# Attention stage re-pipelined: one-bank score tiles, a four-deep transpose ring, and a later schedule for the value and output steps

A Trainium2 kernel in raw Bass, reviewed for correctness before it was run.

## The reference

~~~python
import numpy as np
import jax
import jax.numpy as jnp
def _softmax(x, axis=-1):
    return jax.nn.softmax(x, axis=axis)
def _gelu(x):
    return jax.nn.gelu(x, approximate=True)
def _silu(x):
    return jax.nn.silu(x)
def _sigmoid(x):
    return jax.nn.sigmoid(x)
def _layernorm(x, axis=-1, eps=1e-05):
    m = jnp.mean(x, axis=axis, keepdims=True)
    v = jnp.var(x, axis=axis, keepdims=True)
    return (x - m) / jnp.sqrt(v + eps)
def _scatter_add(tgt, idx, src, axis=0):
    return tgt.at[idx].add(src)
def _segment_sum(src, seg, n):
    return jax.ops.segment_sum(src, seg, n)
kernel_name = 'mk_adj_resnorm_d1_adj_r2_11efc2'
def setup_inputs(seed: int=0):
    np.random.seed(seed)
    _w = jnp.asarray
    def _rec_inputs():
        import jax
        import jax.numpy as jnp
        _gk = jax.random.key(seed)
        x = -0.0005207 + 1.001 * jax.random.normal(jax.random.fold_in(_gk, 1), (4096, 256), jnp.float32)
        _w = (1.0 + jnp.arange(4096, dtype=jnp.float32)) ** (-0.5)
        _w = _w / _w.mean()
        _pij = jnp.clip(0.00195312 * _w[:, None] * _w[None, :], 0.0, 1.0)
        _a = jax.random.uniform(jax.random.fold_in(_gk, 2), (4096, 4096)) < _pij
        _af = _a.astype(jnp.float32)
        adj = _af
        return (x, adj)
    x, adj = _rec_inputs()
    def _L0_gnn_setup():
        import jax, jax.numpy as jnp
        import numpy as np
        N = 2048
        INPUT_DIM = 256
        KEY_DIM = 64
        OUT_DIM = 256
        N_HEADS = 8
        def _xavier_normal(key, shape, gain):
            fan_in, fan_out = (shape[-2], shape[-1])
            std = gain * (2.0 / (fan_in + fan_out)) ** 0.5
            return jax.random.normal(key, shape, dtype=jnp.float32) * std
        key = jax.random.key(seed)
        kx, ka, kk, kq, kv, ko = jax.random.split(key, 6)
        gain = 2.0 ** 0.5
        node_matrix = jax.random.normal(kx, (N, INPUT_DIM), dtype=jnp.float32)
        adjacency_matrix = jax.random.randint(ka, (N, N), 0, 2).astype(jnp.float32)
        Wks = _xavier_normal(kk, (N_HEADS, INPUT_DIM, KEY_DIM), gain)
        Wqs = _xavier_normal(kq, (N_HEADS, INPUT_DIM, KEY_DIM), gain)
        Wvs = _xavier_normal(kv, (N_HEADS, INPUT_DIM, KEY_DIM), gain)
        Wo = _xavier_normal(ko, (N_HEADS, KEY_DIM, OUT_DIM), gain)
        return {'node_matrix': node_matrix, 'adjacency_matrix': adjacency_matrix, 'Wks': Wks, 'Wqs': Wqs, 'Wvs': Wvs, 'Wo': Wo}
    _L0_gnn_all = _L0_gnn_setup()
    _L0_gnn_in = {k: v for k, v in _L0_gnn_all.items() if k in ('Wks', 'Wqs', 'Wvs', 'Wo')}
    del _L0_gnn_all
    return {'x': x, 'adj': adj, 'L0_gnn_Wks': _L0_gnn_in['Wks'], 'L0_gnn_Wqs': _L0_gnn_in['Wqs'], 'L0_gnn_Wvs': _L0_gnn_in['Wvs'], 'L0_gnn_Wo': _L0_gnn_in['Wo']}
def reference(x, adj, L0_gnn_Wks, L0_gnn_Wqs, L0_gnn_Wvs, L0_gnn_Wo):
    import jax
    import jax.numpy as jnp
    def _L0_gnn_ref(node_matrix, adjacency_matrix, Wks, Wqs, Wvs, Wo):
        import jax, jax.numpy as jnp
        import numpy as np
        N = 2048
        INPUT_DIM = 256
        KEY_DIM = 64
        OUT_DIM = 256
        N_HEADS = 8
        def _xavier_normal(key, shape, gain):
            fan_in, fan_out = (shape[-2], shape[-1])
            std = gain * (2.0 / (fan_in + fan_out)) ** 0.5
            return jax.random.normal(key, shape, dtype=jnp.float32) * std
        n = adjacency_matrix.shape[0]
        adj = jnp.maximum(adjacency_matrix, jnp.eye(n, dtype=adjacency_matrix.dtype))
        keys = jnp.einsum('nj,hjk->hnk', node_matrix, Wks)
        queries = jnp.einsum('nj,hjk->hnk', node_matrix, Wqs)
        values = jnp.einsum('nj,hjk->hnk', node_matrix, Wvs)
        key_dim = Wks.shape[-1]
        atts = jnp.einsum('hqk,hmk->hqm', queries, keys) / key_dim ** 0.5
        atts = atts - 1e+16 * (1.0 - adj)[None, :, :]
        atts = jax.nn.softmax(atts, axis=-1)
        return jnp.einsum('hqm,hmk,hko->qo', atts, values, Wo)
    x = _layernorm(x + _L0_gnn_ref(x, adj, L0_gnn_Wks, L0_gnn_Wqs, L0_gnn_Wvs, L0_gnn_Wo), axis=-1)
    return x
_drawn_inputs = setup_inputs
def setup_inputs(seed=0):
    import zlib
    import numpy as np
    out = dict(_drawn_inputs(seed))
    spreads = {}
    factors = {}
    for name, (base, spread) in spreads.items():
        noise = np.random.default_rng([zlib.crc32(name.encode()), seed]).standard_normal(out[name].shape)
        drawn = base * np.exp(spread * noise) if base else spread * noise
        out[name] = jnp.asarray(drawn.astype(out[name].dtype))
    for name, factor in factors.items():
        out[name] = (out[name] * factor).astype(out[name].dtype)
    return out
~~~

## The kernel before

This version passed the check below.

~~~python
from contextlib import ExitStack
import concourse.bass as bass
from concourse import mybir
ALU = mybir.AluOpType
ACT = mybir.ActivationFunctionType
AX = mybir.AxisListType
F32 = mybir.dt.float32
F32R = mybir.dt.float32r
BF16 = mybir.dt.bfloat16
P = 128
BANK = 512
BIG = 1e16
EPS = 1e-5
def due(n):
    return not isinstance(n, int) or n > 0
def projections(nc, x, wk, wq, wv, q_scr, k_scr, v_scr, vb_scr):
    N, D = x.shape
    H, _, DK = wk.shape
    CD = D // P
    CB = BANK // P
    CHUNKS = N // BANK
    PAIRS = H // 2
    TILES = 2 * PAIRS
    RING = 4
    with ExitStack() as ctx:
        def sb(name, shape, dt=F32):
            return ctx.enter_context(nc.sbuf_tensor(name, shape, dt))
        def sem(name):
            return ctx.enter_context(nc.semaphore(name))
        ident = sb("p_ident", [P, P])
        w_sb = [sb("wk_sb", [P, CD, H * DK]), sb("wq_sb", [P, CD, H * DK])]
        wv_sb = sb("wv_sb", [P, CD, H * DK])
        xin = [sb(f"xin{u}", [P, CB, D]) for u in range(2)]
        xT = [sb(f"xT{u}", [P, CD, BANK]) for u in range(2)]
        high = [sb(f"high{s}", [P, BANK], F32R) for s in range(RING)]
        low = [sb(f"low{s}", [P, BANK], F32R) for s in range(RING)]
        v_hl = [sb(f"v_hl{u}", [P, H, CB, 2, DK], F32R) for u in range(2)]
        v_bf = [sb(f"v_bf{u}", [P, H, CB, DK], BF16) for u in range(2)]
        ps_x = [ctx.enter_context(nc.psum_tensor(f"ps_x{c}", [P, BANK], F32)) for c in range(CD)]
        ps_p = [ctx.enter_context(nc.psum_tensor(f"ps_p{s}", [P, BANK], F32)) for s in range(4)]
        ps_v = [ctx.enter_context(nc.psum_tensor(f"ps_v{s}", [P, BANK], F32)) for s in range(2)]
        weights_in = sem("weights_in")
        x_in = [sem(f"x_in{u}") for u in range(2)]
        ident_zero = sem("p_ident_zero")
        ident_done = sem("p_ident_done")
        x_turned = sem("x_turned")
        xT_act = sem("xT_act")
        xT_dve = sem("xT_dve")
        projected = sem("projected")
        high_done = sem("high_done")
        low_done = sem("low_done")
        stored = [sem(f"stored{s}") for s in range(RING)]
        v_made = sem("v_made")
        v_high = sem("v_high")
        v_low = sem("v_low")
        v_stored = [sem(f"v_stored{u}") for u in range(2)]
        block = ctx.enter_context(nc.Block())
        @block.gpsimd
        def _(pool):
            nc.gpsimd.memset(ident[:], 0.0).then_inc(ident_zero, 1)
            pool.wait_ge(ident_zero, 1)
            nc.gpsimd.affine_select(out=ident[:], in_=ident[:], compare_op=ALU.not_equal, fill=1.0,
                                    base=0, pattern=[[-1, P]], channel_multiplier=1).then_inc(ident_done, 1)
            xd = x.rearrange("(n b p) d -> n p b d", p=P, b=CB)
            for u in range(2):
                pool.dma_start(xin[u][:], xd[u]).then_inc(x_in[u], 16)
            with pool.Fori(1, CHUNKS // 2) as r:
                for u in range(2):
                    pool.wait_ge(x_turned, 2 * r + (u - 1))
                    pool.dma_start(xin[u][:], xd[2 * r + u]).then_inc(x_in[u], 16)
        @block.sync
        def _(sp):
            for w, t in ((wk, w_sb[0]), (wq, w_sb[1]), (wv, wv_sb)):
                for c in range(CD):
                    sp.dma_start(t[:, c, :].rearrange("p (h k) -> p h k", h=H),
                                 w[:, c * P:(c + 1) * P, :].rearrange("h p k -> p h k")).then_inc(weights_in, 16)
            def chunk(r, u):
                n = 2 * r + u
                for t in range(TILES):
                    s, pair, scr = t % RING, t // 2, (k_scr, q_scr)[t % 2]
                    sp.wait_ge(high_done, n * TILES + (t + 1))
                    for hh in range(2):
                        sp.dma_start(scr[2 * pair + hh, 0, :, bass.ts(n, BANK)],
                                     high[s][hh * DK:(hh + 1) * DK, :].bitcast(F32)).then_inc(stored[s], 16)
                    sp.wait_ge(low_done, n * TILES + (t + 1))
                    for hh in range(2):
                        sp.dma_start(scr[2 * pair + hh, 1, :, bass.ts(n, BANK)],
                                     low[s][hh * DK:(hh + 1) * DK, :].bitcast(F32)).then_inc(stored[s], 16)
                sp.wait_ge(v_high, n * CB + CB)
                sp.wait_ge(v_low, n * CB + CB)
                sp.dma_start(v_scr[:, :, bass.ts(n, CB), :].rearrange("h p b k -> p h b k"),
                             v_hl[u][:].rearrange("p h b s k -> p h b (s k)").bitcast(F32)).then_inc(v_stored[u], 16)
                sp.dma_start(vb_scr[:, :, bass.ts(n, CB), :].rearrange("h p b k -> p h b k"),
                             v_bf[u][:]).then_inc(v_stored[u], 16)
            with sp.Fori(0, CHUNKS // 2) as r:
                chunk(r, 0)
                chunk(r, 1)
            for u in range(2):
                sp.wait_ge(v_stored[u], 32 * (CHUNKS // 2))
            for s in range(RING):
                sp.wait_ge(stored[s], 64 * CHUNKS * TILES // RING)
        @block.tensor
        def _(pe):
            pe.wait_ge(ident_done, 1)
            def chunk(r, u, first):
                n = 2 * r + u
                pe.wait_ge(x_in[u], 16 * r + 16)
                if not first:
                    pe.wait_ge(xT_act, n)
                    pe.wait_ge(xT_dve, n)
                for c in range(CD):
                    for b in range(CB):
                        last = nc.tensor.transpose(ps_x[c][:, b * P:(b + 1) * P],
                                                   xin[u][:, b, c * P:(c + 1) * P], ident[:])
                last.then_inc(x_turned, 1)
                if first:
                    pe.wait_ge(weights_in, 16 * 3 * CD)
                pe.wait_ge(xT_act, n + 1)
                pe.wait_ge(xT_dve, n + 1)
                for t in range(TILES):
                    w = w_sb[t % 2]
                    pair = t // 2
                    if not first or t >= 4:
                        pe.wait_ge(low_done, n * TILES + (t - 3))
                    for c in range(CD):
                        last = nc.tensor.matmul(ps_p[t % 4][:], w[:, c, pair * P:(pair + 1) * P],
                                                xT[u][:, c, :], start=(c == 0), stop=(c == CD - 1))
                    last.then_inc(projected, 1)
                for b in range(CB):
                    if not first or b >= 2:
                        pe.wait_ge(v_high, n * CB + (b - 1))
                        pe.wait_ge(v_low, n * CB + (b - 1))
                    for c in range(CD):
                        last = nc.tensor.matmul(ps_v[b % 2][:], xT[u][:, c, b * P:(b + 1) * P],
                                                wv_sb[:, c, :], start=(c == 0), stop=(c == CD - 1))
                    last.then_inc(v_made, 1)
            chunk(0, 0, True)
            chunk(0, 1, False)
            with pe.Fori(1, CHUNKS // 2) as r:
                chunk(r, 0, False)
                chunk(r, 1, False)
        def heads(bank):
            return bank[:].rearrange("p (h k) -> p h k", h=H)
        @block.scalar
        def _(act):
            def chunk(r, u, first):
                n = 2 * r + u
                act.wait_ge(x_turned, n + 1)
                if not first:
                    act.wait_ge(v_made, (n - 1) * CB)
                nc.scalar.copy(xT[u][:, 0, :], ps_x[0][:]).then_inc(xT_act, 1)
                for t in range(TILES):
                    act.wait_ge(projected, n * TILES + (t + 1))
                    if not first or t >= RING:
                        act.wait_ge(stored[t % RING], 64 * ((TILES // RING) * n + t // RING))
                    nc.scalar.activation(high[t % RING][:], ps_p[t % 4][:], ACT.Copy,
                                         scale=(1.0, -(DK ** -0.5))[t % 2]).then_inc(high_done, 1)
                if due(r):
                    act.wait_ge(v_stored[u], 32 * r)
                for b in range(CB):
                    act.wait_ge(v_made, n * CB + (b + 1))
                    nc.scalar.copy(v_hl[u][:, :, b, 0, :], heads(ps_v[b % 2]))
                    nc.scalar.copy(v_bf[u][:, :, b, :], heads(ps_v[b % 2])).then_inc(v_high, 1)
            chunk(0, 0, True)
            chunk(0, 1, False)
            with act.Fori(1, CHUNKS // 2) as r:
                chunk(r, 0, False)
                chunk(r, 1, False)
        @block.vector
        def _(dve):
            def chunk(r, u, first):
                n = 2 * r + u
                dve.wait_ge(x_turned, n + 1)
                if not first:
                    dve.wait_ge(v_made, (n - 1) * CB)
                nc.vector.tensor_copy(xT[u][:, 1, :], ps_x[1][:]).then_inc(xT_dve, 1)
                for t in range(TILES):
                    dve.wait_ge(high_done, n * TILES + (t + 1))
                    if not first or t >= RING:
                        dve.wait_ge(stored[t % RING], 64 * ((TILES // RING) * n + t // RING))
                    nc.vector.scalar_tensor_tensor(out=low[t % RING][:], in0=ps_p[t % 4][:],
                                                   scalar=(1.0, -(DK ** -0.5))[t % 2],
                                                   in1=high[t % RING][:].bitcast(F32),
                                                   op0=ALU.mult, op1=ALU.subtract).then_inc(low_done, 1)
                for b in range(CB):
                    dve.wait_ge(v_high, n * CB + (b + 1))
                    nc.vector.tensor_tensor(v_hl[u][:, :, b, 1, :], heads(ps_v[b % 2]),
                                            v_hl[u][:, :, b, 0, :].bitcast(F32), ALU.subtract).then_inc(v_low, 1)
            chunk(0, 0, True)
            chunk(0, 1, False)
            with dve.Fori(1, CHUNKS // 2) as r:
                chunk(r, 0, False)
                chunk(r, 1, False)
def attention(nc, adj, wo, q_scr, k_scr, v_scr, vb_scr, y_scr):
    H, _, DK, N = k_scr.shape
    O = wo.shape[2]
    QB = 2
    G = QB * P
    GROUPS = N // G
    PAIRS = H // 2
    ROUNDS = PAIRS * GROUPS
    S_W = 2 * BANK
    S_ROW = N // S_W
    S_UNIT = QB * S_ROW
    STEPS = N // (2 * P)
    RS = 2 * STEPS
    LAG = STEPS + 3
    TRING = 4
    DIAG = 5
    TILES = 2 * S_UNIT
    WO_AT = LAG + 2 + STEPS - RS
    DRAIN = WO_AT + STEPS + 2
    with ExitStack() as ctx:
        def sb(name, shape, dt=F32):
            return ctx.enter_context(nc.sbuf_tensor(name, shape, dt))
        def sem(name):
            return ctx.enter_context(nc.semaphore(name))
        ident = sb("ident", [P, P])
        k_sb = [sb(f"k_sb{h}", [P, N], F32R) for h in range(2)]
        v_sb = [sb(f"v_sb{h}", [P, N // P, 2 * DK], F32R) for h in range(2)]
        vb_sb = [sb(f"vb_sb{h}", [P, N // P, DK], BF16) for h in range(2)]
        q_hl = [sb(f"q_hl{h}", [P, G], F32R) for h in range(2)]
        q_lh = [sb(f"q_lh{h}", [P, G], F32R) for h in range(2)]
        off_diag = sb("off_diag", [P, P])
        own = sb("own", [P, P])
        kept = sb("kept", [P, P])
        stage = [sb(f"stage{b}", [P, N]) for b in range(QB)]
        mask = [sb(f"mask{b}", [P, N], BF16) for b in range(QB)]
        row = [[sb(f"row{h}{b}", [P, N]) for b in range(QB)] for h in range(2)]
        high = [sb(f"high_w{s}", [P, 2, G], F32R) for s in range(TRING)]
        low = [sb(f"low_w{s}", [P, 2, G], BF16) for s in range(TRING)]
        wo_sb = sb("wo_sb", [P, H, O])
        ext = sb("ext", [P, 2, QB, S_ROW])
        nmax = sb("nmax", [P, 2, QB])
        sums = sb("sums", [P, 2, QB, S_ROW])
        rsum = sb("rsum", [P, 2, QB])
        rinv = sb("rinv", [P, 2, QB])
        o_sb = [sb(f"o_sb{h}", [P, G]) for h in range(2)]
        y_a = sb("y_a", [P, QB, O])
        y_ab = sb("y_ab", [P, QB, O])
        ps_s = [ctx.enter_context(nc.psum_tensor(f"ps_s{s}", [P, S_W], F32)) for s in range(2)]
        ps_t = [ctx.enter_context(nc.psum_tensor(f"ps_t{s}", [P, 2, G], F32)) for s in range(2)]
        ps_oy = [ctx.enter_context(nc.psum_tensor(f"ps_oy{h}", [P, QB, O], F32)) for h in range(2)]
        dve_held = sem("dve_held")
        pool_held = sem("pool_held")
        ident_zero = sem("ident_zero")
        ident_done = sem("ident_done")
        wo_in = sem("wo_in")
        k_in = [sem(f"k_in{h}") for h in range(2)]
        v_in = [sem(f"v_in{h}") for h in range(2)]
        q_in = [sem(f"q_in{h}") for h in range(2)]
        adj_in = [sem(f"adj_in{b}") for b in range(QB)]
        diag_done = sem("diag_done")
        mask_ready = sem("mask_ready")
        scored = sem("scored")
        masked = sem("masked")
        nmax_ready = sem("nmax_ready")
        exp_done = sem("exp_done")
        t_made = sem("t_made")
        high_done = sem("high_w_done")
        low_done = sem("low_w_done")
        pv_done = sem("pv_done")
        o_copied = sem("o_copied")
        y_made = sem("y_made")
        sum_done = sem("sum_done")
        inv_done = sem("inv_done")
        ya_done = sem("ya_done")
        y_ready = sem("y_ready")
        y_stored = sem("y_stored")
        block = ctx.enter_context(nc.Block())
        adj_rows = adj.rearrange("(g b p) n -> g b p n", b=QB, p=P)
        @block.sync
        def _(sp):
            def load_adj(g, b):
                sp.dma_start(stage[b][:], adj_rows[g, b]).then_inc(adj_in[b], 16)
            def load_q(p, g, h):
                src = q_scr[2 * p + h, :, :, bass.ts(g, G)]
                sp.dma_start(q_hl[h][:].bitcast(F32), src.rearrange("s k n -> (s k) n")).then_inc(q_in[h], 16)
                for s in range(2):
                    sp.dma_start(q_lh[h][s * DK:(s + 1) * DK, :].bitcast(F32), src[1 - s]).then_inc(q_in[h], 16)
            def load_k(p, h):
                sp.dma_start(k_sb[h][:].bitcast(F32), k_scr[2 * p + h].rearrange("s k n -> (s k) n")).then_inc(k_in[h], 16)
            def load_v(p, h):
                sp.dma_start(v_sb[h][:].bitcast(F32), v_scr[2 * p + h]).then_inc(v_in[h], 16)
                sp.dma_start(vb_sb[h][:], vb_scr[2 * p + h]).then_inc(v_in[h], 16)
            def ahead(i, p, g, new_v=False, new_k=False):
                for b in range(QB):
                    sp.wait_ge(mask_ready, QB * i + b + 1)
                    load_adj(g, b)
                for h in range(2):
                    if new_v:
                        sp.wait_ge(pv_done, RS * i - (1 - h) * STEPS)
                        load_v(p, h)
                    sp.wait_ge(scored, TILES * i + (h + 1) * S_UNIT)
                    load_q(p, g, h)
                    if new_k:
                        load_k(p, h)
            load_q(0, 0, 0)
            load_k(0, 0)
            for b in range(QB):
                load_adj(0, b)
            load_q(0, 0, 1)
            load_k(0, 1)
            for h in range(2):
                load_v(0, h)
            for h in range(2):
                sp.dma_start(wo_sb[h * DK:(h + 1) * DK], wo.rearrange("h k o -> k h o")).then_inc(wo_in, 16)
            with sp.Fori(0, GROUPS - 1) as g:
                ahead(g, 0, g + 1)
            with sp.Fori(1, PAIRS) as p:
                ahead(p * GROUPS - 1, p, 0, new_k=True)
                ahead(p * GROUPS, p, 1, new_v=True)
                with sp.Fori(1, GROUPS - 1) as g:
                    ahead(p * GROUPS + g, p, g + 1)
        @block.gpsimd
        def _(pool):
            nc.gpsimd.memset(ident[:], 0.0).then_inc(ident_zero, 1)
            pool.wait_ge(ident_zero, 1)
            nc.gpsimd.affine_select(out=ident[:], in_=ident[:], compare_op=ALU.not_equal, fill=1.0,
                                    base=0, pattern=[[-1, P]], channel_multiplier=1).then_inc(ident_done, 1)
            pool.wait_ge(ident_done, 1)
            nc.gpsimd.tensor_scalar(off_diag[:], ident[:], -1.0, 1.0, ALU.mult, ALU.add).then_inc(ident_done, 1)
            pool.wait_ge(ident_done, 2)
            def make_mask(n, g, b):
                pool.wait_ge(adj_in[b], 16 * n + 16)
                diag = stage[b][:, bass.ds(g * G + b * P, P)]
                done = DIAG * (QB * n + b)
                nc.gpsimd.tensor_copy(own[:], diag).then_inc(diag_done, 1)
                nc.gpsimd.tensor_tensor(kept[:], diag, off_diag[:], ALU.mult).then_inc(diag_done, 1)
                pool.wait_ge(diag_done, done + 2)
                pool.sem_inc(pool_held, 1)
                nc.gpsimd.tensor_scalar(own[:], own[:], 1.0, None, ALU.max).then_inc(diag_done, 1)
                pool.wait_ge(diag_done, done + 3)
                nc.gpsimd.tensor_tensor(own[:], own[:], ident[:], ALU.mult).then_inc(diag_done, 1)
                pool.wait_ge(diag_done, done + 4)
                pool.sem_inc(pool_held, 1)
                nc.gpsimd.tensor_tensor(diag, kept[:], own[:], ALU.add).then_inc(diag_done, 1)
                pool.wait_ge(diag_done, done + DIAG)
                read = S_UNIT * (2 * n - 1) + (b + 1) * S_ROW
                if due(read) and due(n):
                    pool.wait_ge(masked, read)
                pool.sem_inc(pool_held, 1)
                nc.gpsimd.tensor_scalar(mask[b][:], stage[b][:], -1.0, -BIG, ALU.add, ALU.mult)\
                    .then_inc(mask_ready, 1)
            def store_y(n):
                pool.wait_ge(y_ready, QB * n + QB)
                pool.dma_start(y_scr[n].rearrange("b p o -> p b o"), y_ab[:]).then_inc(y_stored, 16)
            for b in range(QB):
                make_mask(0, 0, b)
            for b in range(QB):
                make_mask(1, 1, b)
            with pool.Fori(2, ROUNDS) as n:
                store_y(n - 2)
                g = n % GROUPS
                for b in range(QB):
                    make_mask(n, g, b)
            store_y(ROUNDS - 2)
            store_y(ROUNDS - 1)
            pool.wait_ge(y_stored, 16 * ROUNDS)
        @block.tensor
        def _(pe):
            pe.wait_ge(ident_done, 1)
            def scores(i, s):
                h, j = s // STEPS, s % STEPS
                b, c = j // (STEPS // QB), j % (STEPS // QB)
                m = s // 2
                if j == 0:
                    pe.wait_ge(q_in[h], 48 * i + 48)
                    pe.wait_ge(k_in[h], 16 * (i // GROUPS) + 16)
                if s % 2 == 0 and due(TILES * i + m - 1):
                    pe.wait_ge(masked, TILES * i + (m - 1))
                out = ps_s[m % 2][:, (s % 2) * BANK:(s % 2 + 1) * BANK]
                keys = k_sb[h][:, c * BANK:(c + 1) * BANK]
                nc.tensor.matmul(out, q_hl[h][:, b * P:(b + 1) * P], keys, start=True, stop=False)
                last = nc.tensor.matmul(out, q_lh[h][:, b * P:(b + 1) * P], keys, start=False, stop=True)
                if s % 2 == 1:
                    last.then_inc(scored, 1)
            def turn(i, t):
                h, j = t // STEPS, t % STEPS
                c = j // (STEPS // S_ROW)
                if j % (STEPS // S_ROW) == 0:
                    pe.wait_ge(exp_done, TILES * i + (h * S_UNIT + S_ROW + c + 1))
                if due(RS * i + t - 1):
                    pe.wait_ge(low_done, RS * i + (t - 1))
                for k in range(2):
                    for b in range(QB):
                        last = nc.tensor.transpose(ps_t[t % 2][:, k, b * P:(b + 1) * P],
                                                   row[h][b][:, (2 * j + k) * P:(2 * j + k + 1) * P], ident[:])
                last.then_inc(t_made, 1)
            def times_v(i, t):
                h, j = t // STEPS, t % STEPS
                if j == 0:
                    pe.wait_ge(v_in[h], 32 * (i // GROUPS) + 32)
                    if due(i):
                        pe.wait_ge((ya_done, y_ready)[h], QB * i)
                pe.wait_ge(high_done, RS * i + (t + 1))
                for k in range(2):
                    nc.tensor.matmul(ps_oy[h][:, 0, :], v_sb[h][:, 2 * j + k, :], high[t % TRING][:, k, :],
                                     start=(j == 0 and k == 0), stop=False)
                if j % 2 == 1:
                    pe.wait_ge(low_done, RS * i + (t + 1))
                    for u in (t - 1, t):
                        for k in range(2):
                            last = nc.tensor.matmul(ps_oy[h][k * DK:(k + 1) * DK, 0, :],
                                                    vb_sb[h][:, 2 * (u % STEPS) + k, :], low[u % TRING][:, k, :],
                                                    start=False, stop=(j == STEPS - 1 and u == t))
                    last.then_inc(pv_done, 2)
            def times_wo(i, h):
                pe.wait_ge(o_copied, 2 * i + h + 1)
                for b in range(QB):
                    last = nc.tensor.matmul(ps_oy[h][:, b, :], o_sb[h][:, b * P:(b + 1) * P],
                                            wo_sb[:, bass.ds(2 * (i // GROUPS) + h, 1), :].rearrange("p a o -> p (a o)"),
                                            start=True, stop=True)
                last.then_inc(y_made, 1)
            def steps(i, n, scoring=True):
                for s in range(n):
                    if scoring:
                        scores(i, s)
                    for part, lag in ((turn, LAG), (times_v, LAG + 1)):
                        if s >= lag and scoring:
                            part(i, s - lag)
                        elif s < lag and due(i):
                            part(i - 1, s - lag + RS)
                    for h in range(2):
                        if s == WO_AT + h * STEPS and due(i):
                            times_wo(i - 1, h)
            pe.wait_ge(wo_in, 32)
            steps(0, RS)
            steps(1, RS)
            with pe.Fori(2, ROUNDS) as i:
                steps(i, RS)
            steps(ROUNDS, DRAIN, scoring=False)
        @block.scalar
        def _(act):
            def exp_tile(i, h, b, c):
                if c == 0:
                    act.wait_ge(nmax_ready, 2 * QB * i + (h * QB + b + 1))
                tile = row[h][b][:, c * S_W:(c + 1) * S_W]
                nc.scalar.activation(tile, tile, ACT.Exp, bias=nmax[:, h, b:b + 1], scale=-1.0,
                                     accum_out=sums[:, h, b, c:c + 1]).then_inc(exp_done, 1)
            def high_part(i, t):
                act.wait_ge(t_made, RS * i + t + 1)
                if due(RS * i + t + 1 - TRING):
                    act.wait_ge(pv_done, RS * i + (t + 1 - TRING))
                nc.scalar.copy(high[t % TRING][:], ps_t[t % 2][:]).then_inc(high_done, 1)
            def copy_o(i, h):
                act.wait_ge(pv_done, RS * i + (h + 1) * STEPS)
                nc.scalar.copy(o_sb[h][:], ps_oy[h][:, 0, :]).then_inc(o_copied, 1)
            def scale_y(i):
                act.wait_ge(inv_done, 2 * i + 1)
                if due(i):
                    act.wait_ge(y_ready, QB * i)
                act.wait_ge(y_made, 2 * i + 1)
                for b in range(QB):
                    nc.scalar.activation(y_a[:, b, :], ps_oy[0][:, b, :], ACT.Copy,
                                         scale=rinv[:, 0, b:b + 1]).then_inc(ya_done, 1)
            def steps(i, n, scoring=True):
                for s in range(n):
                    if s >= LAG and scoring:
                        high_part(i, s - LAG)
                    elif s < LAG and due(i):
                        high_part(i - 1, s - LAG + RS)
                    for h in range(2):
                        if s == WO_AT - 1 + h * STEPS and due(i):
                            copy_o(i - 1, h)
                    if s == WO_AT + 1 and due(i):
                        scale_y(i - 1)
                    for u in range(2 * QB):
                        for c in range(S_ROW):
                            at = (u + 1) * (STEPS // QB) + 2 * c
                            if at == s and scoring:
                                exp_tile(i, u // QB, u % QB, c)
                            elif at == s + RS and due(i):
                                exp_tile(i - 1, u // QB, u % QB, c)
            steps(0, RS)
            steps(1, RS)
            with act.Fori(2, ROUNDS) as i:
                steps(i, RS)
            steps(ROUNDS, DRAIN, scoring=False)
        @block.vector
        def _(dve):
            def mask_tile(i, m):
                h, b, c = m // S_UNIT, m // S_ROW % QB, m % S_ROW
                if c == 0 and h == 0:
                    dve.wait_ge(mask_ready, QB * i + (b + 1))
                if due(i):
                    dve.wait_ge(t_made, RS * i + (h * STEPS + (c + 1) * (STEPS // S_ROW) - RS))
                dve.wait_ge(scored, TILES * i + (m + 1))
                dve.sem_inc(dve_held, 1)
                nc.vector.tensor_tensor_reduce(row[h][b][:, c * S_W:(c + 1) * S_W], ps_s[m % 2][:],
                                               mask[b][:, c * S_W:(c + 1) * S_W], 1.0, 3e38,
                                               ALU.add, ALU.min, ext[:, h, b, c:c + 1]).then_inc(masked, 1)
                if c == S_ROW - 1:
                    dve.wait_ge(masked, TILES * i + (m + 1))
                    nc.vector.tensor_reduce(nmax[:, h, b:b + 1], ext[:, h, b, :], AX.X, ALU.min)\
                        .then_inc(nmax_ready, 1)
            def low_part(i, t):
                dve.wait_ge(high_done, RS * i + (t + 1))
                nc.vector.tensor_tensor(low[t % TRING][:], ps_t[t % 2][:], high[t % TRING][:].bitcast(F32),
                                        ALU.subtract).then_inc(low_done, 1)
            def invert_sums(i, h):
                dve.wait_ge(o_copied, 2 * i + (h + 1))
                nc.vector.tensor_reduce(rsum[:, h, :], sums[:, h, :, :], AX.X, ALU.add).then_inc(sum_done, 1)
                dve.wait_ge(sum_done, 2 * i + (h + 1))
                nc.vector.reciprocal(rinv[:, h, :], rsum[:, h, :]).then_inc(inv_done, 1)
            def add_y(i):
                dve.wait_ge(inv_done, 2 * i + 2)
                dve.wait_ge(ya_done, QB * i + QB)
                if due(i):
                    dve.wait_ge(y_stored, 16 * i)
                dve.wait_ge(y_made, 2 * i + 2)
                for b in range(QB):
                    nc.vector.scalar_tensor_tensor(out=y_ab[:, b, :], in0=ps_oy[1][:, b, :],
                                                   scalar=rinv[:, 1, b:b + 1], in1=y_a[:, b, :],
                                                   op0=ALU.mult, op1=ALU.add).then_inc(y_ready, 1)
            def steps(i, n, scoring=True):
                for s in range(n):
                    if s >= LAG and scoring:
                        low_part(i, s - LAG)
                    elif s < LAG and due(i):
                        low_part(i - 1, s - LAG + RS)
                    if scoring and s % 2 == 1:
                        mask_tile(i, s // 2)
                    for h in range(2):
                        if s == WO_AT + h * STEPS and due(i):
                            invert_sums(i - 1, h)
                    if s == WO_AT + 1 + STEPS and due(i):
                        add_y(i - 1)
            steps(0, RS)
            steps(1, RS)
            with dve.Fori(2, ROUNDS) as i:
                steps(i, RS)
            steps(ROUNDS, DRAIN, scoring=False)
def residual_norm(nc, x, y_scr, out):
    N, D = x.shape
    ROUNDS, QB = y_scr.shape[:2]
    GROUPS = N // (QB * P)
    PAIRS = ROUNDS // GROUPS
    W = 2
    TB = W * QB
    TILES = GROUPS // W
    with ExitStack() as ctx:
        def sb(name, shape, dt=F32):
            return ctx.enter_context(nc.sbuf_tensor(name, shape, dt))
        def sem(name):
            return ctx.enter_context(nc.semaphore(name))
        part = [[sb(f"part{u}{k}", [P, TB, D]) for k in range(PAIRS + 1)] for u in range(2)]
        stats = [sb(f"stats{u}", [P, TB, 6]) for u in range(2)]
        mv = [sb(f"mv{u}", [P, TB, 2]) for u in range(2)]
        var = [sb(f"var{u}", [P, TB]) for u in range(2)]
        std = [sb(f"std{u}", [P, TB]) for u in range(2)]
        rstd = [sb(f"rstd{u}", [P, TB]) for u in range(2)]
        normed = [sb(f"normed{u}", [P, TB, D]) for u in range(2)]
        part_in = [[sem(f"part_in{u}{k}") for k in range(PAIRS + 1)] for u in range(2)]
        dve_held = sem("norm_held")
        link = sem("link")
        var_ready = sem("var_ready")
        std_ready = sem("std_ready")
        normed_ready = sem("normed_ready")
        stored = [sem(f"out_stored{u}") for u in range(2)]
        LINKS = PAIRS + 3
        block = ctx.enter_context(nc.Block())
        @block.sync
        def _(sp):
            x_tiles = x.rearrange("(t b p) d -> t p b d", p=P, b=TB)
            y_tiles = y_scr.rearrange("(k t w) b p o -> k t p (w b) o", k=PAIRS, w=W)
            def load(t, u):
                sp.dma_start(part[u][PAIRS][:], x_tiles[t]).then_inc(part_in[u][PAIRS], 16)
                for k in range(PAIRS):
                    sp.dma_start(part[u][k][:], y_tiles[k, t]).then_inc(part_in[u][k], 16)
            for u in range(2):
                load(u, u)
            with sp.Fori(1, TILES // 2) as r:
                for u in range(2):
                    sp.wait_ge(normed_ready, 2 * r + (u - 1))
                    load(2 * r + u, u)
        @block.vector
        def _(dve):
            def tile_(r, u):
                t = 2 * r + u
                def chained(ins, k):
                    ins.then_inc(link, 1)
                    dve.wait_ge(link, LINKS * t + k + 1)
                total = part[u][PAIRS]
                dve.wait_ge(part_in[u][PAIRS], 16 * r + 16)
                for k in range(PAIRS):
                    dve.wait_ge(part_in[u][k], 16 * r + 16)
                    chained(nc.vector.tensor_tensor(total[:], total[:], part[u][k][:], ALU.add), k)
                for b in range(TB):
                    last = nc.vector.bn_stats(stats[u][:, b, :], total[:, b, :])
                last.then_inc(link, 1)
                dve.wait_ge(link, LINKS * t + PAIRS + 1)
                dve.sem_inc(dve_held, 1)
                for b in range(TB):
                    last = nc.vector.bn_aggr(mv[u][:, b, :], stats[u][:, b, :])
                chained(last, PAIRS + 1)
                nc.vector.tensor_scalar(var[u][:], mv[u][:, :, 1], EPS, None, ALU.add).then_inc(var_ready, 1)
                dve.wait_ge(std_ready, t + 1)
                chained(nc.vector.reciprocal(rstd[u][:], std[u][:]), PAIRS + 2)
                if due(r):
                    dve.wait_ge(stored[u], 16 * r)
                for b in range(TB):
                    last = nc.vector.tensor_scalar(normed[u][:, b, :], total[:, b, :], mv[u][:, b, 0:1],
                                                   rstd[u][:, b:b + 1], ALU.subtract, ALU.mult)
                last.then_inc(normed_ready, 1)
            tile_(0, 0)
            tile_(0, 1)
            with dve.Fori(1, TILES // 2) as r:
                tile_(r, 0)
                tile_(r, 1)
        @block.scalar
        def _(act):
            out_tiles = out.rearrange("(t b p) d -> t p b d", p=P, b=TB)
            def tile_(r, u):
                t = 2 * r + u
                act.wait_ge(var_ready, t + 1)
                nc.scalar.activation(std[u][:], var[u][:], ACT.Sqrt).then_inc(std_ready, 1)
                act.wait_ge(normed_ready, t + 1)
                act.dma_start(out_tiles[t], normed[u][:]).then_inc(stored[u], 16)
            tile_(0, 0)
            tile_(0, 1)
            with act.Fori(1, TILES // 2) as r:
                tile_(r, 0)
                tile_(r, 1)
            for u in range(2):
                act.wait_ge(stored[u], 16 * (TILES // 2))
def graph_attention(nc, x, adj, wk, wq, wv, wo, out):
    N, D = x.shape
    H, _, DK = wk.shape
    O = wo.shape[2]
    q_scr = nc.dram_tensor("q_scr", [H, 2, DK, N], F32).ap()
    k_scr = nc.dram_tensor("k_scr", [H, 2, DK, N], F32).ap()
    v_scr = nc.dram_tensor("v_scr", [H, P, N // P, 2 * DK], F32).ap()
    vb_scr = nc.dram_tensor("vb_scr", [H, P, N // P, DK], BF16).ap()
    y_scr = nc.dram_tensor("y_scr", [(H // 2) * (N // (2 * P)), 2, P, O], F32).ap()
    projections(nc, x, wk, wq, wv, q_scr, k_scr, v_scr, vb_scr)
    attention(nc, adj, wo, q_scr, k_scr, v_scr, vb_scr, y_scr)
    residual_norm(nc, x, y_scr, out)
_INS = ['x', 'adj', 'L0_gnn_Wks', 'L0_gnn_Wqs', 'L0_gnn_Wvs', 'L0_gnn_Wo']
_OUTS = [((4096, 256), 'float32')]
def kernel(**inputs):
    import numpy as _np
    import concourse.bacc as _bacc
    from concourse import mybir as _mybir
    from concourse.bass_utils import run_bass_kernel_spmd as _run
    nc = _bacc.Bacc("TRN2", target_bir_lowering=False, num_devices=1, dynamic_dma_scratch_size=4096)
    arrays, args = {}, []
    for name in _INS:
        a = _np.ascontiguousarray(inputs[name])
        arrays[f"in_{name}_dram"] = a
        args.append(nc.dram_tensor(f"in_{name}_dram", a.shape, _mybir.dt.from_np(a.dtype), kind="ExternalInput").ap())
    for i, (shape, dtype) in enumerate(_OUTS):
        dt = _mybir.dt.from_np(_np.dtype(dtype))
        args.append(nc.dram_tensor(f"out_{i}_dram", shape, dt, kind="ExternalOutput").ap())
    graph_attention(nc, *args)
    r = _run(nc, [arrays], core_ids=[0])
    return r.results[0]["out_0_dram"]
~~~

## The change

The change divides PSUM differently inside the attention stage. Score tiles shrink from two banks to one, and the banks this frees deepen the transpose ring from two to four. Exponentials keep their 1024-column width through separate `E_W`, `E_ROW` and `EXPS` constants. The value product now trails the transposes by three steps (`PV_LAG`), so TensorE should stall less on the high/low split, and the output steps move with it through `OUT_AT`.

~~~diff
--- before.py
+++ after.py
@@ -198,19 +198,26 @@
     G = QB * P
     GROUPS = N // G
     PAIRS = H // 2
     ROUNDS = PAIRS * GROUPS
-    S_W = 2 * BANK
+    S_W = BANK
+    S_RING = 2
+    T_RING = 4
     S_ROW = N // S_W
     S_UNIT = QB * S_ROW
+    E_W = 2 * S_W
+    E_ROW = N // E_W
+    E_UNIT = QB * E_ROW
     STEPS = N // (2 * P)
     RS = 2 * STEPS
     LAG = STEPS + 3
+    PV_LAG = LAG + 3
     TRING = 4
     DIAG = 5
     TILES = 2 * S_UNIT
-    WO_AT = LAG + 2 + STEPS - RS
-    DRAIN = WO_AT + STEPS + 2
+    EXPS = 2 * E_UNIT
+    OUT_AT = PV_LAG + STEPS - RS
+    DRAIN = OUT_AT + STEPS + 4
     with ExitStack() as ctx:
         def sb(name, shape, dt=F32):
             return ctx.enter_context(nc.sbuf_tensor(name, shape, dt))
         def sem(name):
@@ -231,16 +238,16 @@
         low = [sb(f"low_w{s}", [P, 2, G], BF16) for s in range(TRING)]
         wo_sb = sb("wo_sb", [P, H, O])
         ext = sb("ext", [P, 2, QB, S_ROW])
         nmax = sb("nmax", [P, 2, QB])
-        sums = sb("sums", [P, 2, QB, S_ROW])
+        sums = sb("sums", [P, 2, QB, E_ROW])
         rsum = sb("rsum", [P, 2, QB])
         rinv = sb("rinv", [P, 2, QB])
         o_sb = [sb(f"o_sb{h}", [P, G]) for h in range(2)]
         y_a = sb("y_a", [P, QB, O])
         y_ab = sb("y_ab", [P, QB, O])
-        ps_s = [ctx.enter_context(nc.psum_tensor(f"ps_s{s}", [P, S_W], F32)) for s in range(2)]
-        ps_t = [ctx.enter_context(nc.psum_tensor(f"ps_t{s}", [P, 2, G], F32)) for s in range(2)]
+        ps_s = [ctx.enter_context(nc.psum_tensor(f"ps_s{s}", [P, S_W], F32)) for s in range(S_RING)]
+        ps_t = [ctx.enter_context(nc.psum_tensor(f"ps_t{s}", [P, 2, G], F32)) for s in range(T_RING)]
         ps_oy = [ctx.enter_context(nc.psum_tensor(f"ps_oy{h}", [P, QB, O], F32)) for h in range(2)]
         dve_held = sem("dve_held")
         pool_held = sem("pool_held")
         ident_zero = sem("ident_zero")
@@ -361,31 +368,28 @@
         def _(pe):
             pe.wait_ge(ident_done, 1)
             def scores(i, s):
                 h, j = s // STEPS, s % STEPS
-                b, c = j // (STEPS // QB), j % (STEPS // QB)
-                m = s // 2
+                b, c = j // S_ROW, j % S_ROW
                 if j == 0:
                     pe.wait_ge(q_in[h], 48 * i + 48)
                     pe.wait_ge(k_in[h], 16 * (i // GROUPS) + 16)
-                if s % 2 == 0 and due(TILES * i + m - 1):
-                    pe.wait_ge(masked, TILES * i + (m - 1))
-                out = ps_s[m % 2][:, (s % 2) * BANK:(s % 2 + 1) * BANK]
-                keys = k_sb[h][:, c * BANK:(c + 1) * BANK]
-                nc.tensor.matmul(out, q_hl[h][:, b * P:(b + 1) * P], keys, start=True, stop=False)
-                last = nc.tensor.matmul(out, q_lh[h][:, b * P:(b + 1) * P], keys, start=False, stop=True)
-                if s % 2 == 1:
-                    last.then_inc(scored, 1)
+                if due(TILES * i + s + 1 - S_RING):
+                    pe.wait_ge(masked, TILES * i + (s + 1 - S_RING))
+                keys = k_sb[h][:, c * S_W:(c + 1) * S_W]
+                nc.tensor.matmul(ps_s[s % S_RING][:], q_hl[h][:, b * P:(b + 1) * P], keys, start=True, stop=False)
+                nc.tensor.matmul(ps_s[s % S_RING][:], q_lh[h][:, b * P:(b + 1) * P], keys, start=False, stop=True)\
+                    .then_inc(scored, 1)
             def turn(i, t):
                 h, j = t // STEPS, t % STEPS
-                c = j // (STEPS // S_ROW)
-                if j % (STEPS // S_ROW) == 0:
-                    pe.wait_ge(exp_done, TILES * i + (h * S_UNIT + S_ROW + c + 1))
-                if due(RS * i + t - 1):
-                    pe.wait_ge(low_done, RS * i + (t - 1))
+                c = j // (STEPS // E_ROW)
+                if j % (STEPS // E_ROW) == 0:
+                    pe.wait_ge(exp_done, EXPS * i + (h * E_UNIT + E_ROW + c + 1))
+                if due(RS * i + t + 1 - T_RING):
+                    pe.wait_ge(low_done, RS * i + (t + 1 - T_RING))
                 for k in range(2):
                     for b in range(QB):
-                        last = nc.tensor.transpose(ps_t[t % 2][:, k, b * P:(b + 1) * P],
+                        last = nc.tensor.transpose(ps_t[t % T_RING][:, k, b * P:(b + 1) * P],
                                                    row[h][b][:, (2 * j + k) * P:(2 * j + k + 1) * P], ident[:])
                 last.then_inc(t_made, 1)
             def times_v(i, t):
                 h, j = t // STEPS, t % STEPS
@@ -413,17 +417,17 @@
                                             start=True, stop=True)
                 last.then_inc(y_made, 1)
             def steps(i, n, scoring=True):
                 for s in range(n):
-                    if scoring:
-                        scores(i, s)
-                    for part, lag in ((turn, LAG), (times_v, LAG + 1)):
+                    for part, lag in ((times_v, PV_LAG), (turn, LAG)):
                         if s >= lag and scoring:
                             part(i, s - lag)
                         elif s < lag and due(i):
                             part(i - 1, s - lag + RS)
+                    if scoring:
+                        scores(i, s)
                     for h in range(2):
-                        if s == WO_AT + h * STEPS and due(i):
+                        if s == OUT_AT + 1 + h * STEPS and due(i):
                             times_wo(i - 1, h)
             pe.wait_ge(wo_in, 32)
             steps(0, RS)
             steps(1, RS)
@@ -434,16 +438,16 @@
         def _(act):
             def exp_tile(i, h, b, c):
                 if c == 0:
                     act.wait_ge(nmax_ready, 2 * QB * i + (h * QB + b + 1))
-                tile = row[h][b][:, c * S_W:(c + 1) * S_W]
+                tile = row[h][b][:, c * E_W:(c + 1) * E_W]
                 nc.scalar.activation(tile, tile, ACT.Exp, bias=nmax[:, h, b:b + 1], scale=-1.0,
                                      accum_out=sums[:, h, b, c:c + 1]).then_inc(exp_done, 1)
             def high_part(i, t):
                 act.wait_ge(t_made, RS * i + t + 1)
                 if due(RS * i + t + 1 - TRING):
                     act.wait_ge(pv_done, RS * i + (t + 1 - TRING))
-                nc.scalar.copy(high[t % TRING][:], ps_t[t % 2][:]).then_inc(high_done, 1)
+                nc.scalar.copy(high[t % TRING][:], ps_t[t % T_RING][:]).then_inc(high_done, 1)
             def copy_o(i, h):
                 act.wait_ge(pv_done, RS * i + (h + 1) * STEPS)
                 nc.scalar.copy(o_sb[h][:], ps_oy[h][:, 0, :]).then_inc(o_copied, 1)
             def scale_y(i):
@@ -460,15 +464,15 @@
                         high_part(i, s - LAG)
                     elif s < LAG and due(i):
                         high_part(i - 1, s - LAG + RS)
                     for h in range(2):
-                        if s == WO_AT - 1 + h * STEPS and due(i):
+                        if s == OUT_AT + h * STEPS and due(i):
                             copy_o(i - 1, h)
-                    if s == WO_AT + 1 and due(i):
+                    if s == OUT_AT + 2 and due(i):
                         scale_y(i - 1)
                     for u in range(2 * QB):
-                        for c in range(S_ROW):
-                            at = (u + 1) * (STEPS // QB) + 2 * c
+                        for c in range(E_ROW):
+                            at = (u + 1) * S_ROW + 2 * c
                             if at == s and scoring:
                                 exp_tile(i, u // QB, u % QB, c)
                             elif at == s + RS and due(i):
                                 exp_tile(i - 1, u // QB, u % QB, c)
@@ -482,22 +486,22 @@
             def mask_tile(i, m):
                 h, b, c = m // S_UNIT, m // S_ROW % QB, m % S_ROW
                 if c == 0 and h == 0:
                     dve.wait_ge(mask_ready, QB * i + (b + 1))
-                if due(i):
-                    dve.wait_ge(t_made, RS * i + (h * STEPS + (c + 1) * (STEPS // S_ROW) - RS))
+                if due(i) and c % (E_W // S_W) == 0:
+                    dve.wait_ge(t_made, RS * i + (h * STEPS + (c // 2 + 1) * (STEPS // E_ROW) - RS))
                 dve.wait_ge(scored, TILES * i + (m + 1))
                 dve.sem_inc(dve_held, 1)
-                nc.vector.tensor_tensor_reduce(row[h][b][:, c * S_W:(c + 1) * S_W], ps_s[m % 2][:],
+                nc.vector.tensor_tensor_reduce(row[h][b][:, c * S_W:(c + 1) * S_W], ps_s[m % S_RING][:],
                                                mask[b][:, c * S_W:(c + 1) * S_W], 1.0, 3e38,
                                                ALU.add, ALU.min, ext[:, h, b, c:c + 1]).then_inc(masked, 1)
                 if c == S_ROW - 1:
                     dve.wait_ge(masked, TILES * i + (m + 1))
                     nc.vector.tensor_reduce(nmax[:, h, b:b + 1], ext[:, h, b, :], AX.X, ALU.min)\
                         .then_inc(nmax_ready, 1)
             def low_part(i, t):
                 dve.wait_ge(high_done, RS * i + (t + 1))
-                nc.vector.tensor_tensor(low[t % TRING][:], ps_t[t % 2][:], high[t % TRING][:].bitcast(F32),
+                nc.vector.tensor_tensor(low[t % TRING][:], ps_t[t % T_RING][:], high[t % TRING][:].bitcast(F32),
                                         ALU.subtract).then_inc(low_done, 1)
             def invert_sums(i, h):
                 dve.wait_ge(o_copied, 2 * i + (h + 1))
                 nc.vector.tensor_reduce(rsum[:, h, :], sums[:, h, :, :], AX.X, ALU.add).then_inc(sum_done, 1)
@@ -518,14 +522,14 @@
                     if s >= LAG and scoring:
                         low_part(i, s - LAG)
                     elif s < LAG and due(i):
                         low_part(i - 1, s - LAG + RS)
-                    if scoring and s % 2 == 1:
-                        mask_tile(i, s // 2)
+                    if scoring:
+                        mask_tile(i, s)
                     for h in range(2):
-                        if s == WO_AT + h * STEPS and due(i):
+                        if s == OUT_AT + 1 + h * STEPS and due(i):
                             invert_sums(i - 1, h)
-                    if s == WO_AT + 1 + STEPS and due(i):
+                    if s == OUT_AT + 2 + STEPS and due(i):
                         add_y(i - 1)
             steps(0, RS)
             steps(1, RS)
             with dve.Fori(2, ROUNDS) as i:
~~~

## The check

The check is the build for the chip, then a run in the instruction-level simulator with its race detector on. The run must end, and the outputs must be finite and agree with the reference within bounds. The ways it can end:

A. it passes
B. a data race: two accesses to the same memory (SBUF, PSUM or DRAM) that nothing orders, a PSUM bank conflict among them
C. a semaphore race: a wait that different increments can meet, or an increment or clear that is not ordered with a wait and can change what the wait sees
D. deadlock or hang: instructions wait on each other for ever, whether the build finds the cycle, the simulator stops, or the run times out
E. NaN or inf turns up in an output or on the way
F. wrong values: finite, but they differ from the reference by more than the check allows
G. a read of memory that was never written or still holds another tile's data, or an access out of bounds
H. the build refuses the kernel: no space, an operand or instruction that the hardware rules do not allow, or a check of the builder such as low-precision accumulation
I. the chip stops the program with an error

## The review, before the run

Constants for N=4096: `S_ROW`=8, `S_UNIT`=16, `TILES`=32, `E_ROW`=4, `EXPS`=16, `STEPS`=16, `RS`=32, `LAG`=19, `PV_LAG`=22, `OUT_AT`=6, `DRAIN`=26. Let T = 32i+s.

**Space.** PSUM holds 2 `ps_s`, 4 `ps_t` and 2 `ps_oy` tensors of one bank each, eight in all. SBUF grows only by 64 bytes per partition, in `ext`. Safe.

**`ps_s`.** `scores` waits for `masked` ≥ T-1, so tile T-2 has been read before its bank is rewritten. `mask_tile` waits for `scored` ≥ T+1. `scored` now rises once per step, 32 per round, which matches SP's `TILES * i + (h + 1) * S_UNIT`. Pool's `read` value still names the last use of `mask[b]` in round n-1. Safe.

**`ps_t`, `high`, `low`.** `turn` waits for `low_done` ≥ t-3, which frees the bank used by t-4. `high_part` waits for `pv_done` ≥ t-3. When that value is odd, the pair completes in `times_v(T-22)`, which TensorE issues before `turn(T-19)` in the same step. No cycle results.

**`row` and `nmax`.** For even c, `mask_tile` waits for the four turns that read the same 1024 columns. The following odd c comes later on the same engine. Those turns waited for the exponentials, so rewriting `nmax` is also ordered. `exp_done` targets 16i+4(2h+1)+c+1, which matches the ScalarE order.

**`ps_oy`, `o_sb`, `y_a`, `y_ab`.** `copy_o` runs at s=6 and 22, `times_wo` at 7 and 23, `scale_y` at 8 and `add_y` at 24. The next `times_v` at s=22 waits for `ya_done`, and the one at s=38 waits for `y_ready`. The drain reaches step 25, past `add_y` at 24. Safe.

**V, K and Q reloads.** `pv_done` reaches RS*i-16 at s=5 and RS*i at s=21. The new V is needed at s=22 and s=38. No deadlock.

**`sums` deserves the least trust.** ScalarE writes it through `accum_out=sums[:, h, b, c:c + 1]`. VectorE reads it in `invert_sums(i-1, h)`, now at s=7 and s=23. The exponentials of round i that overwrite it start at s=8 (u=0) and s=24 (u=2), gated by `nmax_ready`.

- Old schedule: `invert_sums` ran at s=5 and 21, and the minima for u=0 and u=2 came at s=7 and 23. VectorE had finished reading `sums` before it raised `nmax_ready`, so that semaphore also protected `sums`.
- New schedule: the minima still fall at s=7 and 23 (m=7, m=23), but the inversion falls in the same steps. In `steps`, `mask_tile(i, s)` comes before `invert_sums(i - 1, h)`. `nmax_ready` therefore rises before the old sums are read.
- For h=0 another wait closes the gap. At s=8 `scale_y(i-1)` precedes the exponential and executes `act.wait_ge(inv_done, 2 * i + 1)`, which follows the reduction.
- For h=1 no such wait exists. At s=24 ScalarE waits for `t_made` ≥ 32i+6, `pv_done` ≥ 32i+2 and `nmax_ready` ≥ 4i+3.
- The TensorE path behind those waits needs `low_done` ≥ 32i+2, `masked` ≥ 32i+22 and `o_copied` ≥ 2i. VectorE satisfies its share of these before the inversion, and `o_copied` comes from ScalarE.
- `sum_done` is awaited only by VectorE. The h=1 `inv_done` count is awaited only in `add_y`, also on VectorE.

So `exp_tile(i, 1, 0, 0)` writes `sums[:, 1, 0, 0]` with nothing ordering it after `invert_sums(i-1, 1)` reads `sums[:, 1, :, :]`. This first arises at i=1, in the unrolled code. The small reduction would probably win against a 1024-column exponential, so values may well be right. The Trainium skill's architecture overview says engines run in parallel and synchronise only through semaphores, so that timing is not an order.

**Numerics and initialisation.** The minimum over eight 512-column pieces equals the one over four 1024-column pieces. Each `sums` slot is written before it is read.

A 2%, B 88%, C 2%, D 3%, E 1%, F 2%, G 1%, H 1%, I 0%.

Forecast: B

## The result

The version failed with a data race.

~~~text
RaceCondition: Single-core race (core 0)
WRITE(sums) without proper synchronization with prior op READ(sums) which is DVE instruction #263, but this WRITE is only synchronized with DVE instructions through #262.
Prior Instruction I-3887 : DVE TensorReduce wait:S[o_copied]>=2 out=[dt.float32@rsum_set+2:[[4, 128], [1, 2]]] in=[dt.float32@sums_set+8:[[16, 128], [4, 2], [1, 4]]] op=AluOpType.add axis=AxisListType.X  update:S[sum_done]++1
Current Instruction I-3280 : ACT Activation wait:S[nmax_ready]>=7 out=[dt.float32@row10_set:[[4096, 128], [1, 1024]], dt.float32@sums_set+8:[[16, 128], [1, 1]]] in=[dt.float32@row10_set:[[4096, 128], [1, 1024]], dt.float32@nmax_set+2:[[4, 128], [1, 1]], -1, 0] func=ActivationFunctionType.Exp  update:S[exp_done]++1
~~~

## The repair

A later version passed the same check. Against the failing version:

~~~diff
--- before.py
+++ after.py
@@ -503,7 +503,7 @@
                 nc.vector.tensor_tensor(low[t % TRING][:], ps_t[t % T_RING][:], high[t % TRING][:].bitcast(F32),
                                         ALU.subtract).then_inc(low_done, 1)
             def invert_sums(i, h):
-                dve.wait_ge(o_copied, 2 * i + (h + 1))
+                dve.wait_ge(exp_done, EXPS * i + (h + 1) * E_UNIT)
                 nc.vector.tensor_reduce(rsum[:, h, :], sums[:, h, :, :], AX.X, ALU.add).then_inc(sum_done, 1)
                 dve.wait_ge(sum_done, 2 * i + (h + 1))
                 nc.vector.reciprocal(rinv[:, h, :], rsum[:, h, :]).then_inc(inv_done, 1)
@@ -525,11 +525,12 @@
                         low_part(i - 1, s - LAG + RS)
                     if scoring:
                         mask_tile(i, s)
-                    for h in range(2):
-                        if s == OUT_AT + 1 + h * STEPS and due(i):
-                            invert_sums(i - 1, h)
                     if s == OUT_AT + 2 + STEPS and due(i):
                         add_y(i - 1)
+                    if s == STEPS + S_ROW and scoring:
+                        invert_sums(i, 0)
+                    if s == S_ROW and due(i):
+                        invert_sums(i - 1, 1)
             steps(0, RS)
             steps(1, RS)
             with dve.Fori(2, ROUNDS) as i:
~~~

## Which parts matter

Each of these was run through the same check:

- only the part of the repair at lines 506 to 506 (from `dve.wait_ge(o_copied, 2 * i + (h + 1))`) of the failing version: failed with a data race, as before
- only the part of the repair at lines 528 to 533 (from `for h in range(2):`) of the failing version: deadlocked ("DeadlockException: Deadlock detected! / simulate(): machine quiescent with 43 timeline(s) still parked — deadlock: /   core 0 I-1476: parked on SemWait { wait: SyncWait { sync_type: semaphore, id: 136, ant_name: Some("masked"), wait_mode: sem_ge_imm, wait_value: Some(32), wait_reg: None }, receive_overhead_ns: 8 }")

## Why

The fault is a write-after-read on `sums` between ScalarE and VectorE.

**Decoding the message.** The prior instruction waits for `o_copied` >= 2 and reads `sums_set+8`. `sums` is `[P, 2, QB, E_ROW]`, so offset 8 is h=1. With `dve.wait_ge(o_copied, 2 * i + (h + 1))`, that is `invert_sums(0, 1)`. The current instruction waits for `nmax_ready` >= 7, which is 4i+2h+b+1 for i=1, h=1, b=0. It writes one element at `sums_set+8`, so it is `exp_tile(1, 1, 0, 0)`.

**Order of events.** `OUT_AT` is 6, so VectorE calls `invert_sums(0, 1)` in `steps(1, RS)` at s = 6+1+16 = 23. In that step `mask_tile(i, s)` stands earlier in the text. It handles m=23, where c=7, so it raises `nmax_ready` to 4+3 = 7. Only then does VectorE reduce the old `sums[:, 1, :, :]`.

ScalarE's exponential at s=24 needs `nmax_ready` >= 7, which covers VectorE only up to the minimum over `ext`. The next VectorE reduction is the reader. This agrees with the tool: reader #263, writer synchronized through #262.

Before the change `WO_AT` was 5, so the inversion ran at s=5 and 21 and the b=0 minima came at s=7 and 23. `nmax_ready` then also ordered the reads of `sums`. The change moved the inversions to s=7 and 23, behind the minima.

**What the repair does.** `invert_sums(i, 0)` now runs at s = `STEPS + S_ROW` = 24 of its own round, after the h=0 exponentials at s=8 to 22. `invert_sums(i - 1, 1)` runs at s = `S_ROW` = 8. The last h=1 exponentials of round i-1 run at s=0, 2, 4 and 6 of round i.

The next writers of `sums` wait for minima raised at s=7 of round i+1 (h=0) and s=23 of round i (h=1). Both minima follow the reads in VectorE's order, so `nmax_ready` orders the reads again. This is a cure, not a silenced check.

**The new wait alone (line 506)** raced as before. It makes the read wait for the old exponentials, but does not place the read ahead of `nmax_ready`.

**The move alone (lines 528 to 533)** deadlocked.

- On VectorE, `invert_sums(0, 0)` at s=24 of `steps(0, RS)` stands after `mask_tile(0, 24)` and before `mask_tile(0, 25)`. It waits for `o_copied` >= 1.
- On ScalarE, the holder `copy_o(0, 0)` stands at s=6 of `steps(1, RS)`, after all of `steps(0, RS)`.
- ScalarE stops first at s=28 in `high_part(0, 9)`, which needs `t_made` >= 10.
- On TensorE, `turn(0, 9)` at s=28 stands after `scores(0, 27)`, which waits for `masked` >= 26.
- VectorE has raised `masked` only to 25, so the circle closes.

The new wait therefore makes the move possible. `exp_done` >= 16i+8 is met by ScalarE's s=22 in the same round. It also orders the rewrite of `rinv[:, 0, :]` after `scale_y(i-1)`, which ScalarE issues at s=8.

Moving `add_y` above the inversions looks incidental, since it uses `rinv[:, 1, ...]` while `invert_sums(i, 0)` writes h=0. That was not run separately.

**Not settled.** The deadlock text names one parked wait, `masked` >= 32. Pool's `make_mask(1, 1, 1)`, TensorE's `scores(1, 1)` and VectorE's own wait after m=31 all compute 32, so the text alone does not identify its engine; the circle above, in which TensorE and VectorE stop earlier, points to Pool. Whether the outputs of the failing version were right is not shown. Keeping the old wait and merely placing the inversion ahead of `mask_tile` in the step is not run.

## On a chip

It could do harm: the Trainium skill's architecture overview gives semaphores as the only synchronisation between engines, so an early exponential may overwrite a partial sum and give a wrong softmax denominator. The window looks narrow, because the read directly follows the minimum on VectorE, while by the skill's "ScalarE: Activation LUTs" page a 1024-column activation takes roughly a microsecond. No chip run is shown, so whether it would ever fire is an inference.

## The review in hindsight

The review was right, down to the instruction pair. The deciding step was to ask what had protected `sums` before the change and to compare schedules: "VectorE had finished reading `sums` before it raised `nmax_ready`, so that semaphore also protected `sums`." It then read the text order inside one step, where `mask_tile(i, s)` precedes `invert_sums(i - 1, h)`, and saw the protection disappear.

It also separated the two heads correctly. h=0 is closed by the `inv_done` wait in `scale_y`, which ScalarE executes before the exponential at s=8. h=1 has no such wait. The tool reported h=1, at i=1, as the review stated, and did not stop at the earlier h=0 pair.

It looked for an indirect path through TensorE (`t_made`, `pv_done`, `masked`, `low_done`) before calling the pair unordered. No real flaw bears on the result.

## What to carry to other kernels

When a change shifts step numbers in a hand-synchronised pipeline, list for each reused buffer the semaphore that ordered its last read before its next write, including one raised for another purpose. Such a semaphore protects a read only if the read is ordered before the increment, so where one engine issues both, check their text order when they land in the same step. When moving an operation earlier to restore that order, recheck its own wait: here the old `o_copied` wait at the new place deadlocked, and the new wait at the old place still raced.
